# A change to a kernel

A Trainium2 kernel in Tile. Each change is traced through the code before it is run; then its result is given, and at the end why.

## The inputs

From the reference program:

~~~python
kernel_name = 'mk_adaln_ffn_d1_seqx_r2_f89b1b'
~~~

The reference program's inputs, by name, type and shape:

~~~text
x: float32 [8, 1024, 512]
cond_512: float32 [8, 256]
L0_cond_weight: float32 [512, 512]
L0_cond_bias: float32 [512]
L0_cond_affine_w: float32 [512, 256]
L0_cond_affine_b: float32 [512]
L0_ffn_router_w: float32 [64, 512]
L0_ffn_e_bias: float32 [64]
L0_ffn_gate_w: float32 [64, 512, 256]
L0_ffn_up_w: float32 [64, 512, 256]
L0_ffn_down_w: float32 [64, 256, 512]
L0_ffn_sh_gate_w: float32 [512, 1024]
L0_ffn_sh_up_w: float32 [512, 1024]
L0_ffn_sh_down_w: float32 [1024, 512]
~~~

## The kernel

This version passes the check below. Parts that the changes do not touch are left out, as marked.

~~~python
from contextlib import ExitStack
import numpy as np
import concourse.bacc as bacc
import concourse.bass as bass
import concourse.tile as tile
from concourse import mybir
from concourse._compat import with_exitstack
from concourse.bass_utils import run_bass_kernel_spmd
F32 = mybir.dt.float32
F32R = mybir.dt.float32r
I32 = mybir.dt.int32
AF = mybir.ActivationFunctionType
ALU = mybir.AluOpType
AX = mybir.AxisListType
ET = mybir.EngineType
PSUM = bass.MemoryType.PSUM
IOA = bass.IndirectOffsetOnAxis
P = 128
B, L, C = 8, 1024, 512
N = B * L
WD = 256
E, K, H, HS = 64, 8, 256, 1024
G, EPG, TG = 8, 8, 4
TT = 512
NT = N // TT
NB = N // P
KC = C // P
HC = HS // P
QT = 512
NH = E
NP = E
NF = 85
NU = NF + NH // 4 + NP // 2
TBITS = 4
GROUPS = [(b, 1 << b) for b in range(TBITS - 1, -1, -1)]
NX = (1 << TBITS) - 1
NSB = (NU + NX) * 4
NE = NH + NP + NF + NX
NTRASH = 4 * P
BIG = 1.0e30
C_ID, C_TRI, C_CUM, C_ONE, C_IOTA = 0, 128, 256, 320, 448
C_GRP = C_IOTA + NH + NP + NF
C_END = C_GRP + 8
def _consts():
    c = np.zeros((P, C_END), np.float32)
    c[:, C_ID:C_ID + P] = np.eye(P)
    c[:, C_TRI:C_TRI + P] = -np.tril(np.ones((P, P)), -1)
    c[:E, C_CUM:C_CUM + E] = np.triu(np.ones((E, E)))
    c[:, C_ONE:C_ONE + P] = 1.0
    c[:, C_IOTA:C_END] = np.concatenate([np.arange(NH), NH + 2 * np.arange(NP), NH + 2 * NP + 4 * np.arange(NF), 4 * np.arange(8)])[None, :]
    return c
@with_exitstack
def body(ctx, tc, xT, x, condT, wT, vecs, affT, rwT, ebias, wexp, shgu, shdn, cst, out):
    nc = tc.nc
    V, S, PE, GP, SP = nc.vector, nc.scalar, nc.tensor, nc.gpsimd, nc.sync
    def sub(o, a, b):
        V.tensor_tensor(o, a, b, ALU.subtract)
    def split(hi, lo, src):
        S.copy(hi, src)
        sub(lo, src, hi.bitcast(F32))
    y_d = nc.dram_tensor("y_d", [N + NTRASH, C], F32).ap()
    yT_d = nc.dram_tensor("yT_d", [NT, P, KC * TT], F32).ap()
    NR = N // P
    tab_d = nc.dram_tensor("tab_d", [E * NR + 4, 2 * P], F32).ap()
    places = tab_d.rearrange("r (s w) -> (r s) w", w=2)
    pp = ctx.enter_context(tc.tile_pool(name="pp", bufs=1, reuse_waits="tile"))
    cs = pp.tile([P, C_END], F32, name="cs")
    ident = cs[:, C_ID:C_ID + P]
    ones = cs[:, C_ONE:C_ONE + P]
    idr = pp.tile([P, P], F32R, name="idr")
    oner = pp.tile([P, P], F32R, name="oner")
    trir = pp.tile([P, P], F32R, name="trir")
    tokw = pp.tile([P, 2 * NSB], F32, name="tokw")
    slot_tok, slot_w = tokw[:, :NSB].bitcast(I32), tokw[:, NSB:]
    iexp = pp.tile([1, NE], I32, name="iexp")
    tbit = pp.tile([P, 8], I32, name="tbit")
    dctx = ExitStack()
    rctx, cctx = ExitStack(), ExitStack()
    FIRST = dict(xg=8, wg=2, wd=2, gh=1, gl=1, xh=1, xl=1)
    RX, ROC, RXG = 2, 6, 12
    sw = rctx.enter_context(tc.tile_pool(name="sw", bufs=1, side="right", reuse_waits="tile"))
    rp = rctx.enter_context(tc.tile_pool(name="rp", bufs=1, side="right", reuse_waits="tile"))
    yp = dctx.enter_context(tc.tile_pool(name="yp", bufs=6, reuse_waits="tile"))
    hp = dctx.enter_context(tc.tile_pool(name="hp", bufs=2, reuse_waits="tile"))
    psg = dctx.enter_context(tc.tile_pool(name="psg", bufs=3, space=PSUM, reuse_waits="tile"))
    score = rp.tile([P, NB, E], F32, name="score")
    mask = rp.tile([P, NB // 8, E, 8], F32R, name="mask")
    ebb = rp.tile([P, E], F32, name="ebb")
# ... lines 89 to 91 left out
    def gate_up(j, c):
        yh, yl = ys[j]
        pr = []
        for q in range(2):
            p_ = psg.tile([P, TT], F32, name="gu")
            n = 0
            for k in range(KC):
                for w_, y_ in ((guh[c], yh), (guh[c], yl), (gul[c], yh)):
                    PE.matmul(p_, lhsT=w_[:, q * KC + k], rhs=y_[k], start=n == 0, stop=n == 3 * KC - 1)
                    n += 1
            pr.append(p_)
        hb[j, c] = pr
    def hidden(j, c):
        pr = hb[j, c]
        h = hp.tile([P, TT], F32, name="h", bufs=1)
        hh = hp.tile([P, TT], F32R, name="hh")
        hl = hp.tile([P, TT], F32R, name="hl")
        S.activation(h, pr[0], AF.Silu)
        V.tensor_tensor(h, h, pr[1], ALU.mult)
        split(hh, hl, h)
        hb[j, c] = (hh, hl)
    gur = {}
    def fetch_gu(hc, stage, bufs):
        gur[hc] = stage.tile([P, 2 * KC, P], F32, name="gur", bufs=bufs)
        SP.dma_start(gur[hc], shgu[hc])
    def load_gu(hc):
        raw = gur.pop(hc)
        guh[hc] = sw_of(hc).tile([P, 2 * KC, P], F32R, name=f"guh{hc}")
        gul[hc] = sw_of(hc).tile([P, 2 * KC, P], F32R, name=f"gul{hc}")
        split(guh[hc], gul[hc], raw)
    pools = {}
    def sw_of(hc):
        return sw if hc < len(GUA) else pools["swb"]
    NBC = 8
    BURST = 8
    MA = 1
    GUA = (1, 2, 13)
    rank0 = rp.tile([P, NBC, G, G], F32, name="rank0")
    ebase = rp.tile([P, E], F32, name="ebase")
    erow = rp.tile([E, 1], F32, name="erow")
    block = rp.tile([P, P], F32, name="block")
    four = rp.tile([P, P], F32, name="four")
    four0 = rp.tile([P, 1], F32, name="four0")
    V.memset(rank0, 0.0)
    def route_mask(c):
        bs = slice(c * NBC, (c + 1) * NBC)
        sb = rp.tile([P, NBC, E], F32, name="sb")
        e1 = rp.tile([P, NBC, E], F32, name="e1")
        V.tensor_tensor(sb, score[:, bs], ebb.unsqueeze(1).to_broadcast([P, NBC, E]), ALU.add)
        s4 = sb.rearrange("p b (g j) -> p (b g) j", j=EPG)
        e4 = e1.rearrange("p b (g j) -> p (b g) j", j=EPG)
        NG = NBC * G
        m1 = rp.tile([P, NG], F32, name="m1")
        m2 = rp.tile([P, NG], F32, name="m2")
        cn = rp.tile([P, NG], F32, name="cn")
        V.tensor_reduce(m1, s4, axis=AX.X, op=ALU.max)
        yield 1.3
        V.tensor_tensor(e4, s4, m1.unsqueeze(2).to_broadcast([P, NG, EPG]), ALU.is_equal)
        V.tensor_reduce(cn, e4, axis=AX.X, op=ALU.add)
        yield 1.3
        V.scalar_tensor_tensor(e4, e4, -BIG, s4, ALU.mult, ALU.add)
        V.tensor_reduce(m2, e4, axis=AX.X, op=ALU.max)
        yield 1.3
        V.tensor_scalar(cn, cn, 1.5, -BIG, ALU.is_lt, ALU.mult)
        V.tensor_tensor(cn, cn, m1, ALU.add)
        V.tensor_tensor(m2, m2, cn, ALU.max)
        V.tensor_tensor(m1, m1, m2, ALU.add)
        gs = m1.rearrange("p (b g) -> p b g", g=G)
        for g in range(G):
            if g:
                V.tensor_tensor(rank0[:, :, g, :g], gs[:, :, :g], gs[:, :, g:g + 1].to_broadcast([P, NBC, g]), ALU.is_ge)
            if g < G - 1:
                V.tensor_tensor(rank0[:, :, g, g + 1:], gs[:, :, g + 1:], gs[:, :, g:g + 1].to_broadcast([P, NBC, G - 1 - g]), ALU.is_gt)
            if g == 3:
                yield 0.8
        yield 0.8
        V.tensor_reduce(cn, rank0.rearrange("p b g j -> p (b g) j"), axis=AX.X, op=ALU.add)
        V.tensor_scalar(cn, cn, TG - 0.5, -BIG, ALU.is_gt, ALU.mult)
        yield 1
        V.tensor_tensor(s4, s4, cn.unsqueeze(2).to_broadcast([P, NG, EPG]), ALU.add)
        yield 0.7
        v8 = rp.tile([P, NBC, 8], F32, name="v8")
        for b in range(NBC):
            V.max(v8[:, b], sb[:, b])
            V.match_replace(e1[:, b], v8[:, b], sb[:, b], -2.0 * BIG)
            if b == NBC // 2:
                yield 1.2
        yield 1.2
        V.tensor_scalar(mask[:, c].rearrange("p e b -> p b e"), e1, -1.5 * BIG, None, ALU.is_lt)
        yield 0.7
    with ExitStack() as actx:
        wa = actx.enter_context(tc.tile_pool(name="wa", bufs=1, reuse_waits="tile"))
        xa = actx.enter_context(tc.tile_pool(name="xa", bufs=2, reuse_waits="tile"))
        psa = actx.enter_context(tc.tile_pool(name="psa", bufs=1, space=PSUM, reuse_waits="tile"))
        xs, xhl, st = {}, {}, {}
        af = xa.tile([P, 2, C], F32, name="af", tag="yf")
        SP.dma_start(af, affT.rearrange("(k p) o -> p k o", p=P))
        cd = wa.tile([P, 2, B], F32, name="cd")
        S.dma_start(cd, condT.rearrange("(k p) b -> p k b", p=P))
        vc = wa.tile([P, 2, KC], F32, name="vc")
        S.dma_start(vc, vecs)
        wr = xa.tile([P, KC, C], F32, name="wr", tag="yf")
        wv = wT.rearrange("(k p) o -> k p o", p=P)
        def load_x(j):
            xs[j] = [xa.tile([P, TT], F32, name="xr", bufs=6) for _ in range(KC)]
            for k in range(KC):
                SP.dma_start(xs[j][k], xT[j, :, k * TT:(k + 1) * TT])
        xs[0] = [xa.tile([P, TT], F32, name="xr", bufs=6) for _ in range(KC)]
        for k in range(KC):
            SP.dma_start(wr[:, k], wv[k])
            S.dma_start(xs[0][k], xT[0, :, k * TT:(k + 1) * TT])
        rr = wa.tile([P, KC, E], F32, name="rr")
        SP.dma_start(rr, rwT.rearrange("(k p) e -> p k e", p=P))
        SP.dma_start(cs, cst)
        SP.dma_start(ebb, ebias.to_broadcast([P, E]))
        wh = wa.tile([P, KC, C], F32R, name="wh")
        wl = wa.tile([P, KC, C], F32R, name="wl")
        rhl = wa.tile([P, KC, 2, E], F32R, name="rhl")
        dc = wa.tile([P, KC, B], F32, name="dc")
        sty = wa.tile([P, KC, B], F32, name="sty")
        sty2 = wa.tile([P, KC, B], F32, name="sty2")
        w2 = xa.tile([P, KC, C], F32, name="w2", tag="yt")
        def styles():
            ps0 = [psa.tile([P, n, B], F32, name="ps0", tag="py", bufs=3) for n in (1, KC - 1)]
            for m in range(KC):
                for k in range(2):
                    PE.matmul(ps0[m > 0][:, max(m - 1, 0)], lhsT=af[:, k, m * P:(m + 1) * P], rhs=cd[:, k], start=k == 0, stop=k == 1)
            for k in range(KC):
                S.copy(wh[:, k], wr[:, k])
                if k < 2:
                    ks = slice(0, 1) if k == 0 else slice(1, KC)
                    n = ks.stop - ks.start
                    V.scalar_tensor_tensor(sty[:, ks], ps0[k], 1.0 / 16.0, vc[:, 1, ks].unsqueeze(2).to_broadcast([P, n, B]), ALU.mult, ALU.add)
                split_x(0, k)
                sub(wl[:, k], wr[:, k], wh[:, k].bitcast(F32))
                if k == 1:
                    V.tensor_tensor(sty2, sty, sty, ALU.mult)
                GP.tensor_tensor(w2[:, k], wr[:, k], wr[:, k], ALU.mult)
        def demodulation():
            ps1 = psa.tile([P, KC, B], F32, name="psm")
            for m in range(KC):
                for k in range(KC):
                    PE.matmul(ps1[:, m], lhsT=w2[:, k, m * P:(m + 1) * P], rhs=sty2[:, k], start=k == 0, stop=k == KC - 1)
            vv = wa.tile([P, KC, B], F32, name="vv")
            t0 = wa.tile([P, KC, B], F32, name="t0")
            V.tensor_scalar(vv, ps1, 1.0e-8, None, ALU.add)
            S.activation(t0, vv, AF.Sqrt)
            V.reciprocal(dc, t0)
            V.tensor_tensor(t0, dc, dc, ALU.mult)
            V.tensor_tensor(t0, t0, vv, ALU.mult)
            V.tensor_scalar(t0, t0, -0.5, 1.5, ALU.mult, ALU.add)
            V.tensor_tensor(dc, dc, t0, ALU.mult)
        z = xa.tile([P, C], F32, name="z", tag="yt")
        V.memset(z, 0.0)
        for r in range(NTRASH // P):
            SP.dma_start(y_d[N + r * P:N + (r + 1) * P], z)
            SP.dma_start(out[N + r * P:N + (r + 1) * P], z)
        def split_x(j, k):
            b = j * TT // L
            if k == 0:
                xhl[j] = ([], [])
            h = xa.tile([P, TT], F32R, name="xh", bufs=6)
            l = xa.tile([P, TT], F32R, name="xl", bufs=6)
            S.activation(h, xs[j][k], AF.Copy, scale=sty[:, k, b:b + 1])
            V.scalar_tensor_tensor(l, xs[j][k], sty[:, k, b:b + 1], h.bitcast(F32), ALU.mult, ALU.subtract)
            xhl[j][0].append(h)
            xhl[j][1].append(l)
        pys = {}
        def cond_to(j, m):
            if m == 0:
                st[j] = (xa.tile([P, KC, TT], F32, name="yf"), [], [])
            for l_, name in zip(st[j][1:], ("yh", "yl")):
                l_.append(yp.tile([P, TT], F32R, name=name))
            pys[j, m] = psg.tile([P, TT], F32, name="gu") if j == 0 and m == KC - 1 else psa.tile([P, TT], F32, name="py", bufs=3)
        def cond(j, m, k):
            hs, ls = xhl[j]
            for n, (w_, x_) in enumerate(((wh, hs), (wh, ls), (wl, hs))):
                PE.matmul(pys[j, m], lhsT=w_[:, k, m * P:(m + 1) * P], rhs=x_[k], start=k == 0 and n == 0, stop=k == KC - 1 and n == 2)
        def cond_out(j, m):
            b = j * TT // L
            yf, yh, yl = st[j]
            py = pys.pop((j, m))
            S.activation(yf[:, m], py, AF.Identity, bias=vc[:, 0, m:m + 1], scale=dc[:, m, b:b + 1])
            V.tensor_scalar(yf[:, m], yf[:, m], 256.0, -256.0, ALU.min, ALU.max)
            S.copy(yh[m], yf[:, m])
        def cond_lo(j, m):
            yf, yh, yl = st[j]
            sub(yl[m], yf[:, m], yh[m].bitcast(F32))
            rows(j, m)
            if j < NT - 1:
                SP.dma_start(yT_d[j, :, m * TT:(m + 1) * TT], yf[:, m])
        lts = {}
        def logits(j):
            yf, yh, yl = st[j]
            plt = psa.tile([P, TT], F32, name="plt")
            n = 0
            for k in range(KC):
                for y_ in (yh, yl):
                    PE.matmul(plt, lhsT=rhl[:, k].rearrange("p a e -> p (a e)"), rhs=y_[k], start=n == 0, stop=n == 2 * KC - 1)
                    n += 1
            lts[j] = xa.tile([P, TT], F32, name="lt")
            S.copy(lts[j], plt)
        yts = {}
        def rows(j, m):
            if m == 0:
                yts[j] = xa.tile([P, TT // 32, KC, 32], F32, name="yt")
            yt = yts[j]
            V.transpose(yt[:, :, m], st[j][0][:, m].rearrange("p (t a) -> p t a", a=32))
            if m == KC - 1:
                for q in range(4):
                    SP.dma_start(
                        y_d[j * TT:(j + 1) * TT, q * P:(q + 1) * P].rearrange("(t a) c -> a t c", a=32),
                        yt[32 * q:32 * q + 32].rearrange("p t m b -> p t (m b)"),
                    )
        def scores(j):
            plg = psa.tile([P, 4, 2, E], F32, name="psm")
            for s in range(4):
                PE.transpose(plg[:, s].rearrange("p a e -> p (a e)"), lts[j][:, s * P:(s + 1) * P], ident)
            lg = xa.tile([P, 4, E], F32, name="lg")
            S.copy(lg, plg[:, :, 0])
            V.tensor_tensor(lg, lg, plg[:, :, 1], ALU.add)
            S.activation(score[:, 4 * j:4 * j + 4], lg, AF.Sigmoid)
            scored[0] += 4
            del st[j]
            del lts[j]
        def early_masks():
            for c in range(MA):
                while scored[0] < (c + 1) * NBC:
                    yield
                for _ in route_mask(c):
                    yield
        scored = [0]
        mgen = early_masks()
        pat = tokw[:, :8 * P]
        pati = xa.tile([P, 4 * P], I32, name="pati", tag="lt")
        GP.iota(pati, pattern=[[1, 4 * P]], base=N, channel_multiplier=0)
        GP.memset(pat, 0.0)
        V.tensor_copy(pat.rearrange("p (s w) -> p w s", w=2)[:, 0], pati)
        def ramp(n, *args, **kw):
            t = xa.tile([P, N * K // P], I32, name="ramp", tag="lt")
            GP.iota(t[:, :n], *args, **kw)
            return t[:, :n]
        def constants():
            t = xa.tile([P, N * K // P], I32, name="ramp", tag="lt")
            GP.iota(t.rearrange("p (b k) -> p b k", k=K), pattern=[[P, NB], [0, K]], base=0, channel_multiplier=1)
            V.tensor_copy(tokw[:, :2 * N * K // P].rearrange("p (s w) -> p w s", w=2)[:, 0], t)
            V.tensor_copy(ebase, ramp(E, pattern=[[N, E]], base=0, channel_multiplier=0))
            V.tensor_copy(erow, ramp(1, pattern=[[0, 1]], base=-E * NR, channel_multiplier=NR)[:E])
            t = ramp(P, pattern=[[1, P]], base=0, channel_multiplier=0)
            V.tensor_copy(block, t)
            V.tensor_scalar(t, t, 3, None, ALU.bitwise_and)
            V.tensor_copy(four, t)
            t = ramp(1, pattern=[[0, 1]], base=0, channel_multiplier=1)
            V.tensor_scalar(t, t, 3, None, ALU.bitwise_and)
            V.tensor_scalar(four0, t, float(E * NR), None, ALU.add)
        def clear(r):
            SP.dma_start(
                tab_d[:E * NR].rearrange("(p r f) w -> p r (f w)", p=P, f=4)[:, 2 * r:2 * r + 2],
                pat.unsqueeze(1).to_broadcast([P, 2, 8 * P]),
            )
            if r == 0:
                SP.dma_start(tab_d[E * NR:].rearrange("(a r) w -> a (r w)", a=1), pat[0:1])
        with tc.manual_schedule(engines={ET.PE, ET.Activation, ET.DVE}):
            styles()
            load_x(1)
            for m in range(KC):
                cond_to(0, m)
            for k in range(KC):
                if k == KC - 1:
                    for q in range(KC):
                        split_x(1, q)
                    demodulation()
                for m in range(KC):
                    cond(0, m, k)
            for m in range(KC):
                cond_out(0, m)
                if m:
                    cond_lo(0, m - 1)
            V.tensor_copy(idr, ident)
            V.tensor_copy(oner, ones)
            V.tensor_copy(trir, cs[:, C_TRI:C_TRI + P])
            split(rhl[:, :, 0], rhl[:, :, 1], rr)
            for j in range(1, NT):
                more = j + 1 < NT
                if more:
                    load_x(j + 1)
                if j in GUA:
                    fetch_gu(GUA.index(j), xa, 1)
                if 3 <= j < 7:
                    clear(j - 3)
                if j == 9:
                    constants()
                for m in range(KC):
                    cond_to(j, m)
                    for k in range(KC):
                        cond(j, m, k)
                    for k in ((0,), (1,), (), (2, 3))[m] if more else ():
                        split_x(j + 1, k)
                    cond_out(j, m)
                    cond_lo(j - (m == 0), (m - 1) % KC)
                    if m == 1 and j >= 2:
                        scores(j - 2)
                    elif j >= 3 and m % 2 == 0:
                        next(mgen, None)
                logits(j - 1)
                if j in GUA:
                    load_gu(GUA.index(j))
            cond_lo(NT - 1, KC - 1)
            ys[NT - 1] = st[NT - 1][1:]
            gate_up(NT - 1, 0)
            scores(NT - 2)
            hidden(NT - 1, 0)
            logits(NT - 1)
            scores(NT - 1)
            for _ in mgen:
                pass
    wg, wd = [None] * 3, [None] * 3
    gh, gl, dh, dl, hh, hl = ([None] * 2 for _ in range(6))
    xh, xl = [None] * RX, [None] * RX
    hf, oc, xg = [None] * 3, [None] * ROC, [None] * RXG
    pt, po, pg = [None] * 2, [None] * 2, [None] * 4
    kinds = [
        (wg, [P, 2048], F32, "wg"), (wd, [P, 1024], F32, "wd"), (xg, [P, C], F32R, "xg"),
        (gh, [P, 2048], F32R, "gh"), (gl, [P, 2048], F32R, "gl"), (xh, [P, KC, QT], F32R, "xh"), (xl, [P, KC, QT], F32R, "xl"),
        (dh, [P, 1024], F32R, "dh"), (dl, [P, 1024], F32R, "dl"), (hh, [P, 2, QT], F32R, "hh"), (hl, [P, 2, QT], F32R, "hl"),
        (hf, [P, QT], F32, "hf"), (oc, [P, C], F32, "oc"),
    ]
    pkinds = [(pt, [P, KC, P], F32R, "pt"), (pg, [P, QT], F32, "pg"), (po, [P, C], F32, "po")]
    def allot(pool, kinds, most):
        for lst, shape, dt, name in kinds:
            for q in range(min(len(lst), most.get(name, len(lst)) if most else len(lst))):
                if lst[q] is None and (not most or name in most):
                    lst[q] = pool.tile(shape, dt, name=f"{name}{q}")
    class Unit:
        def __init__(self, unit, block, nb, i):
            self.unit, self.block, self.nb, self.i = unit, block, nb, i
            self.kind = {1: 0, 4: 1, 2: 2}[nb]
            self.q, self.xq, self.e = i % 2, i % RX, None
    held = {}
    line = [None]
    def queued(i_):
        i_ = getattr(i_, "ins", i_)
        if line[0] is not None:
            tc.add_manual_dep(i_, line[0].name, mybir.DependencyInfo(mybir.DependencyClass.NoSync, mybir.DependencyReason.DATA), reason="the order of GpSimd's transfers")
        line[0] = i_
        return i_
    def pt_of(g):
        return pt[g % 2 if pt[1] is not None else 0]
    def load(u, a):
        if u.e is None:
            u.e = SP.value_load(iexp[0:1, u.unit:u.unit + 1], min_val=0, max_val=E - 1)
        dst, lo, n = ((wg, 0, 2048), (wd, 2048, 1024))[a]
        src = wexp[bass.ds(u.e, 1), :, lo:lo + n].rearrange("a p f -> p (a f)")
        had = held.get((u.kind, a))
        held[u.kind, a] = u.e
        if had is None:
            SP.dma_start(dst[u.kind], src)
        else:
            SP.dma_start(dst[u.kind], src, cond=u.e != had)
    def gather(u, s, g):
        queued(GP.indirect_dma_start(xg[g % RXG].bitcast(F32), None, y_d, IOA(slot_tok[:, u.block + s:u.block + s + 1], 0)))
    def turn_x(u, s, g):
        for k in range(KC):
            PE.transpose(pt_of(g)[:, k], xg[g % RXG][:, k * P:(k + 1) * P], idr)
    def x_hi(u, s, g):
        S.copy(xh[u.xq][:, :, s * P:(s + 1) * P], pt_of(g).bitcast(F32))
    def x_lo(u, s, g):
        sl = slice(s * P, (s + 1) * P)
        sub(xl[u.xq][:, :, sl], pt_of(g).bitcast(F32), xh[u.xq][:, :, sl].bitcast(F32))
    def w_hi(u, c):
        a, sl = (gh, slice(c * 1024, (c + 1) * 1024)) if c < 2 else (dh, slice(0, 1024))
        S.copy(a[u.q][:, sl], (wg, wg, wd)[c][u.kind][:, sl])
    def w_lo(u, c):
        h_, l_, sl = (gh, gl, slice(c * 1024, (c + 1) * 1024)) if c < 2 else (dh, dl, slice(0, 1024))
        sub(l_[u.q][:, sl], (wg, wg, wd)[c][u.kind][:, sl], h_[u.q][:, sl].bitcast(F32))
    def part(u, o, m, out):
        n, w = 0, u.nb * P
        for k in range(KC):
            c = 1024 * o + k * H + m * P
            for w_, x_ in ((gh, xh), (gh, xl), (gl, xh)):
                PE.matmul(out, lhsT=w_[u.q][:, c:c + P], rhs=x_[u.xq][:, k, :w], start=n == 0, stop=n == 3 * KC - 1)
                n += 1
    def half(u, i, out):
        n = 0
        for k in (0, 1) if i == 0 else (2, 3):
            for x_, w_ in ((xh, gh), (xl, gh), (xh, gl)):
                wv = w_[u.q].rearrange("p (o k h) -> p k o h", o=2, k=KC)
                PE.matmul(out.rearrange("p (o h) -> p o h", o=2), lhsT=x_[u.xq][:, k, :P], rhs=wv[:, k], start=n == 0 and i == 0, stop=n == 5 and i == 1)
                n += 1
    def turn_h(u, f, b):
        for m in range(2):
            PE.transpose(pg[b % 4][:, m * P:(m + 1) * P], hf[f % 3][:, m * P:(m + 1) * P], ident)
    def down_c(u, s, d):
        n = 0
        for k in range(2):
            for h_, w_ in ((hh, dh), (hh, dl), (hl, dh)):
                PE.matmul(po[d % 2], lhsT=h_[u.q][:, k, s * P:(s + 1) * P], rhs=w_[u.q][:, k * C:(k + 1) * C], start=n == 0, stop=n == 5)
                n += 1
    def weigh(u, s, d):
        S.mul(oc[d % ROC], po[d % 2], slot_w[:, u.block + s:u.block + s + 1])
    def scatter(u, s, d):
        i_ = queued(GP.indirect_dma_start(out, IOA(slot_tok[:, u.block + s:u.block + s + 1], 0), oc[d % ROC], None, compute_op=ALU.add))
        u.sent = getattr(u, "sent", [])
        for p in u.sent:
            tc.declare_no_dep(i_, p, reason="a unit's rows differ")
        u.sent.append(i_)
    class Task:
        def __init__(self, eng, dur, lag, due, do, after):
            self.eng, self.dur, self.lag, self.due, self.do = eng, dur, lag, due, do
            self.after = [p for p in after if p is not None]
            self.left, self.then, self.ready, self.start = 0, [], 0.0, None
    DOWN = {1: (-8.5, 1.0), 2: (0.0, 4.2), 4: (3.4, 5.4)}
    TURN = {1: (9.9, 1.0), 2: (1.4, 3.4), 4: (16.6, 0.0)}
    def plan(units):
        tasks, T = [], {}
        def add(key, eng, dur, lag, due, do, *after):
            t = Task(eng, dur, lag, due, do, after)
            T[key] = t
            tasks.append(t)
            return t
        get = T.get
        ng = nb_ = nf_ = nd = 0
        bank, hfs, gts, dns = {}, {}, {}, {}
        last_of = {}
        at = 0.0
        gu_len = {1: 2 * 1.37, 2: 4 * 1.45, 4: 4 * 2.73}
        for n, u in enumerate(units):
            w = u.nb * P
            i, kind = u.i, u.kind
            lw = last_of.get(kind)
            last_of[kind] = i
            due = at
            for a in range(2):
                before = [T[lw, x, 2 if a else c] for x in ("wh", "wl") for c in ((0, 1) if a == 0 else (2,))] if lw is not None else []
                add((i, "load", a), "SP", 0.1, 12.0 if a == 0 else 8.0, due - 22 + 4 * a, lambda u=u, a=a: load(u, a), *before)
            for c in range(2):
                add((i, "wh", c), "ACT", 1.08, 0.15, due - 4.8 + 2.2 * c, lambda u=u, c=c: w_hi(u, c), T[i, "load", 0], get((i - 2, "gu")))
                add((i, "wl", c), "DVE", 1.22, 0.15, due - 3.7 + 2.2 * c, lambda u=u, c=c: w_lo(u, c), T[i, "wh", c], get((i - 2, "gu")))
            xlo = []
            for s in range(u.nb):
                g = ng
                ng += 1
                t0 = due - TURN[u.nb][0] - (u.nb - 1 - s) * TURN[u.nb][1]
                gts[g] = (i, "turn", s)
                add((i, "gather", s), "POOL", 1.3, 4.5, t0 - 9, lambda u=u, s=s, g=g: gather(u, s, g), get(gts.get(g - RXG)))
                add((i, "turn", s), "PE", 0.34, 0.45, t0, lambda u=u, s=s, g=g: turn_x(u, s, g), T[i, "gather", s], get(("xlo", g - 2)))
                add((i, "xh", s), "ACT", 0.62, 0.15, t0 + 0.6, lambda u=u, s=s, g=g: x_hi(u, s, g), T[i, "turn", s], get((i - RX, "gu")))
                xlo.append(add((i, "xl", s), "DVE", 0.69, 0.15, t0 + 1.3, lambda u=u, s=s, g=g: x_lo(u, s, g), T[i, "xh", s], get((i - RX, "gu"))))
                T["xlo", g] = xlo[-1]
            lo = []
            hq = [T[i - 2, "down", s] for s in range(units[n - 2].nb)] if n >= 2 else []
            def wait_bank(b):
                return [bank[b - 4]] if b >= 4 else []
            def wait_hf(f):
                return hfs.get(f - 3, [])
            if u.nb == 1:
                b, f = nb_, nf_
                nb_, nf_ = nb_ + 2, nf_ + 1
                g0 = add((i, "gu0"), "PE", 1.37, 0.1, due, lambda u=u, b=b: half(u, 0, pg[b % 4]), *xlo, T[i, "wl", 0], T[i, "wl", 1], *wait_bank(b))
                g1 = add((i, "gu"), "PE", 1.37, 0.5, due + 1.37, lambda u=u, b=b: half(u, 1, pg[b % 4]), g0)
                si = add((i, "si"), "ACT", 0.37, 0.15, due + 3.0, lambda b=b, f=f: S.activation(hf[f % 3][:, :256], pg[b % 4][:, :256], AF.Silu), g1, *wait_hf(f))
                mu = add((i, "mu"), "DVE", 0.40, 0.15, due + 3.4, lambda b=b, f=f: V.tensor_tensor(hf[f % 3][:, :256], hf[f % 3][:, :256], pg[b % 4][:, 256:], ALU.mult), si)
                bank[b] = mu
                th = add((i, "th"), "PE", 0.3, 0.5, due + 3.9, lambda u=u, f=f, b=b: turn_h(u, f, b + 1), mu, *wait_bank(b + 1))
                o_ = lambda a, u=u: a[u.q][:, :, :P]
                p_ = lambda b=b: pg[(b + 1) % 4][:, :256].rearrange("p (m s) -> p m s", m=2)
                h_ = add((i, "hh"), "ACT", 0.37, 0.15, due + 4.6, lambda o_=o_, p_=p_: S.copy(o_(hh), p_()), th, *hq)
                l_ = add((i, "hl"), "DVE", 0.40, 0.15, due + 5.0, lambda o_=o_, p_=p_: sub(o_(hl), p_(), o_(hh).bitcast(F32)), h_, *hq)
                bank[b + 1] = l_
                hfs[f] = [th]
                lo = [l_]
                ddue = due + 5.6
            elif u.nb == 2:
                b, f = nb_, nf_
                nb_, nf_ = nb_ + 2, nf_ + 1
                prev = []
                for o in range(2):
                    for m in range(2):
                        p = add((i, "gu") if o and m else (i, "gu", o, m), "PE", 1.45, 0.5, due + 1.45 * (2 * o + m),
                                lambda u=u, o=o, m=m, b=b: part(u, o, m, pg[(b + o) % 4][:, m * 256:(m + 1) * 256]),
                                *xlo, T[i, "wl", o], *(wait_bank(b + o) if m == 0 else []), *prev)
                        prev = [p]
                    if o == 0:
                        si = add((i, "si"), "ACT", 0.61, 0.15, due + 3.2, lambda b=b, f=f: S.activation(hf[f % 3], pg[b % 4], AF.Silu), p, *wait_hf(f))
                        bank[b] = si
                mu = add((i, "mu"), "DVE", 0.69, 0.15, due + 6.1, lambda b=b, f=f: V.tensor_tensor(hf[f % 3], hf[f % 3], pg[(b + 1) % 4], ALU.mult), si, p)
# ... lines 578 to 616 left out
            at += gu_len[u.nb] + u.nb * (0.34 + 1.37) + (0.3 if u.nb == 1 else 0)
        return tasks, T
    def arrange(tasks, done=()):
        for t in tasks:
# ... lines 621 to 627 left out
        def finish_(t, end):
            for x in t.then:
                x.left -= 1
                x.ready = max(x.ready, end)
                if x.left == 0 and x.start is None:
                    open_[x.eng].append(x)
# ... lines 634 to 659 left out
        assert all(t.start is not None for t in tasks)
        return order
    units, count = [], [0, 0, 0]
    want = (NH, NP, NF)
# ... lines 664 to 677 left out
    with ExitStack() as bctx:
        pools["swb"] = bctx.enter_context(tc.tile_pool(name="swb", bufs=1, reuse_waits="tile"))
        xb = bctx.enter_context(tc.tile_pool(name="xb", bufs=2, reuse_waits="tile"))
        psb = bctx.enter_context(tc.tile_pool(name="psb", bufs=1, space=PSUM, reuse_waits="tile"))
        sbt = rctx.enter_context(tc.tile_pool(name="sbt", bufs=1, side="right", reuse_waits="tile"))
        psr = rctx.enter_context(tc.tile_pool(name="psr", bufs=1, space=PSUM, side="right", reuse_waits="tile"))
        dnh, dnl = {}, {}
        def fetch_dn(hc):
            gur["d", hc] = xb.tile([P, C], F32, name="dnr", tag="gur")
            SP.dma_start(gur["d", hc], shdn[hc * P:(hc + 1) * P])
        def load_dn(hc):
            raw = gur.pop(("d", hc))
            dnh[hc] = pools["swb"].tile([P, C], F32R, name=f"dnh{hc}")
            dnl[hc] = pools["swb"].tile([P, C], F32R, name=f"dnl{hc}")
            split(dnh[hc], dnl[hc], raw)
        HOP = None
        def route_slots():
            ps = psr.tile([P, 512], F32, name="ps")
            twa = tokw[:, :2 * N * K // P].rearrange("p (c b k w) -> p c b k w", b=8, k=K, w=2)
            burst, landed = [], []
            upto = None
            for c in range(NB // NBC):
                if c >= MA:
                    yield from route_mask(c)
                so = sbt.tile([P, E, 8], F32R, name="so")
                d1 = sbt.tile([P, E, 8], F32, name="d1")
# ... lines 704 to 707 left out
                upto = sbt.tile([P, E], F32R, name="upto", bufs=2)
                V.tensor_copy(upto, so[:, :, 7].bitcast(F32))
                def over():
                    PE.matmul(ps, lhsT=oner, rhs=so.rearrange("p e b -> p (e b)"), start=True, stop=False)
                    PE.matmul(ps, lhsT=trir, rhs=mask[:, c].rearrange("p e b -> p (e b)"), start=False, stop=True)
                later.append(over)
                yield HOP
                sc = rp.tile([P, E, 8], F32, name="sc", tag="sb")
                V.tensor_tensor(sc, ps.rearrange("p (e b) -> p e b", b=8), ebase.unsqueeze(2).to_broadcast([P, E, 8]), ALU.add)
                V.tensor_tensor(sc, sc, mask[:, c].bitcast(F32), ALU.mult)
                yield 1.4
                mv = sc.rearrange("p e b -> p b e")
                p8 = sbt.tile([P, 8, 8], F32, name="p8")
# ... lines 721 to 723 left out
                w8 = sbt.tile([P, 8, 8], F32, name="w8")
                for k in range(K):
                    q = rp.tile([P, 8, E], F32, name="q", tag="e1")
# ... lines 727 to 730 left out
                ws = sbt.tile([P, 8], F32, name="ws")
# ... lines 732 to 736 left out
                ad = sbt.tile([P, 8, K], I32, name="ad", bufs=3)
                V.tensor_scalar(ad, p8, -1.0, None, ALU.add)
                yield 1.0
                for b in range(8):
                    for k in range(K):
                        i_ = GP.indirect_dma_start(places, IOA(ad[:, b, k:k + 1], 0), tw[:, b, k], None)
                        i_ = getattr(i_, "ins", i_)
                        if len(burst) == BURST:
                            landed[:], burst[:] = burst, []
                        for p in landed:
                            tc.add_manual_dep(i_, p.name, mybir.DependencyInfo(mybir.DependencyClass.Sync, mybir.DependencyReason.DATA), reason="bursts of writes")
# ... lines 748 to 753 left out
            ecnt = sbt.tile([E, 8], F32, name="ecnt")
            eci = sbt.tile([E, 4], I32, name="eci")
            ed = sbt.tile([E, E], F32, name="ed", tag="d1")
            V.tensor_tensor(ed, ps[:E, :E], ident[:E, :E], ALU.mult)
            V.tensor_reduce(ecnt[:, 0:1], ed, axis=AX.X, op=ALU.add)
            V.tensor_scalar(ecnt[:, 0:1], ecnt[:, 0:1], float(P - 1), None, ALU.add)
            V.tensor_copy(eci[:, 0:1], ecnt[:, 0:1])
            V.tensor_scalar(eci[:, 0:1], eci[:, 0:1], 7, None, ALU.logical_shift_right)
            V.tensor_scalar(eci[:, 1:2], eci[:, 0:1], 2, None, ALU.logical_shift_right)
            V.tensor_scalar(eci[:, 2:3], eci[:, 0:1], 1, 1, ALU.logical_shift_right, ALU.bitwise_and)
            V.tensor_scalar(eci[:, 3:4], eci[:, 0:1], 1, None, ALU.bitwise_and)
            V.tensor_copy(ecnt[:, 1:4], eci[:, 1:4])
            def cumulate():
                PE.matmul(ps[:E, 1:4], lhsT=cs[:E, C_CUM:C_CUM + E], rhs=ecnt[:, 1:4], start=True, stop=True)
                PE.matmul(ps[:, 4:7], lhsT=ones[:E], rhs=ecnt[:, 1:4], start=True, stop=True)
            later.append(cumulate)
            yield HOP
            ti = sbt.tile([P, 8], I32, name="ti")
            tf = sbt.tile([P, 4], F32, name="tf")
            tb = sbt.tile([P, 8], I32, name="tb")
            gp = sbt.tile([P, 8], F32, name="gp")
# ... lines 775 to 779 left out
            V.tensor_copy(tf[:, 1:2], ti[:, 3:4])
            V.tensor_scalar(ti[:, 4:5], ps[:, 4:5], tf[:, 1:2], float(-NU), ALU.add, ALU.add)
            V.tensor_scalar(ti[:, 5:6], ti[:, 4:5], 0, None, ALU.max)
            yield 1.8
            V.tensor_scalar(tbit[:, TBITS:TBITS + 1], ti[:, 5:6], 1, None, ALU.min)
            for b in range(TBITS - 1, -1, -1):
                V.tensor_scalar(tbit[:, b:b + 1], ti[:, 5:6], b, 1, ALU.logical_shift_right, ALU.bitwise_and)
                V.tensor_scalar(tb[:, b:b + 1], ti[:, 5:6], b + 1, b + 1, ALU.logical_shift_right, ALU.logical_shift_left)
            yield 1.5
# ... lines 789 to 792 left out
            g2 = sbt.tile([E, 8], F32, name="g2")
            ex = sbt.tile([E, NX], F32, name="ex")
# ... lines 795 to 800 left out
            ic = sbt.tile([E, NE], F32, name="ic", tag="so")
# ... lines 802 to 808 left out
            ie = sbt.tile([1, 2, NE], F32, name="ie", tag="d1")
            V.tensor_scalar(ie[:, 0], ps[:1, 192:192 + NE], E - 0.5, -float(E), ALU.is_gt, ALU.mult)
            V.tensor_tensor(ie[:, 1], ie[:, 0], ps[:1, 192:192 + NE], ALU.add)
            V.tensor_scalar(ie[:, 0], ie[:, 1], E - 0.5, -float(E), ALU.is_gt, ALU.mult)
            V.tensor_tensor(ie[:, 1], ie[:, 0], ie[:, 1], ALU.add)
            V.tensor_scalar(iexp, ie[:, 1], float(E - 1), None, ALU.min)
            yield HOP
            lim = sbt.tile([E, 3, 3], F32, name="lim")
            size, ends = (4.0, 2.0, 1.0), (4, 5, 6)
            for r in range(3):
                V.tensor_copy(lim[:, r, 1:2], ecnt[:, ends[r]:ends[r] + 1])
                V.scalar_tensor_tensor(lim[:, r, 0:1], ecnt[:, 1 + r:2 + r], -size[r], ecnt[:, ends[r]:ends[r] + 1], ALU.mult, ALU.add)
                if r == 0:
                    V.tensor_tensor(lim[:, r, 2:3], erow, lim[:, r, 0:1], ALU.subtract)
                else:
                    V.scalar_tensor_tensor(erow, ecnt[:, r:r + 1], size[r - 1], erow, ALU.mult, ALU.add)
                    V.tensor_tensor(lim[:, r, 2:3], erow, lim[:, r, 0:1], ALU.subtract)
            yield 2.0
            for g in range(0, NSB, P):
                n = min(P, NSB - g)
                bk = sbt.tile([E, 2, P], F32, name="bk")
                V.tensor_scalar(bk[:, 0], block[:E], float(g), None, ALU.add)
                m0 = 4 * NU - g
                if m0 < n:
                    V.tensor_copy(bk[:, 0, m0:n].rearrange("e (u f) -> e u f", f=4), ex.unsqueeze(2).to_broadcast([E, NX, 4]))
                    V.tensor_tensor(bk[:, 0, m0:n], bk[:, 0, m0:n], four[:E, m0:n], ALU.add)
                V.tensor_tensor(bk[:, 1], bk[:, 0], four[:E], ALU.subtract)
                inn = sbt.tile([E, 3, P], F32, name="inn", tag="so")
                for r in range(3):
# ... lines 838 to 840 left out
                def row(inn=inn, n=n, g=g // P):
                    for r in range(3):
                        PE.matmul(ps[:n, g:g + 1], lhsT=inn[:, r, :n], rhs=ones[:E, 0:1], start=r == 0, stop=r == 2)
                later.append(row)
                yield HOP
            NG = (NSB + P - 1) // P
            rows_ = sbt.tile([P, NG], I32, name="rows_")
            V.tensor_scalar(rows_[:, :NG - 1], ps[:, :NG - 1], four0, None, ALU.add)
            n = NSB - (NG - 1) * P
            V.tensor_scalar(rows_[:n, NG - 1:], ps[:n, NG - 1:NG], four0[:n], None, ALU.add)
            tg = []
            for pool, t in ((rp, "sb"), (rp, "e1"), (sbt, "d1")):
                two = pool.tile([P, 2, 2 * P], F32, name="tg", tag=t)
                tg += [two[:, 0], two[:, 1]]
            for g in range(NG):
                n = min(P, NSB - g * P)
                GP.indirect_dma_start(tg[g][:n], None, tab_d, IOA(rows_[:n, g:g + 1], 0))
            while len(holding):
                yield HOP
# ... lines 860 to 863 left out
                    def turn(gs_=gs_, w=w, a=a):
                        for g in gs_:
                            n = min(P, NSB - g * P)
                            PE.transpose(ps[:, (g - a) * P:(g - a) * P + n], tg[g][:n].rearrange("b (s w) -> b w s", w=2)[:, w], ident[:n, :n])
# ... lines 868 to 871 left out
        rst = sbt.tile([P, E * 8], F32, name="rst")
# ... lines 873 to 877 left out
        def fetch_y(j, k):
            gur["y", j, k] = xb.tile([P, TT], F32, name="yr", tag="gur")
            SP.dma_start(gur["y", j, k], yT_d[j, :, k * TT:(k + 1) * TT])
        def load_y(j, k):
            yh, yl = ys.setdefault(j, ([], []))
            yh.append(yp.tile([P, TT], F32R, name="yh"))
            yl.append(yp.tile([P, TT], F32R, name="yl"))
            split(yh[k], yl[k], gur.pop(("y", j, k)))
        acc = {}
        def down(j, c):
            hh, hl = hb.pop((j, c))
            if c == 0:
                acc[j] = [psb.tile([P, C], F32, name=f"po{s}") for s in range(4)]
            for s in range(4):
                ts = slice(s * P, (s + 1) * P)
                for n, (h_, w_) in enumerate(((hh, dnh), (hh, dnl), (hl, dnh))):
                    PE.matmul(acc[j][s], lhsT=h_[:, ts], rhs=w_[c], start=c == 0 and n == 0, stop=c == HC - 1 and n == 2)
        begun = []
        def early(*key):
            byname[key].do()
            begun.append(byname[key])
        def early_x(s):
            for q in ("turn", "xh", "xl"):
                early(0, q, s)
        xn = {}
        def fetch_res(j):
            for s in range(4):
                r = j * TT + s * P
                xn[s] = xb.tile([P, C], F32, name="xn", bufs=4)
                SP.dma_start(xn[s], x[r:r + P])
        def finish(j):
            for s in range(4):
                r = j * TT + s * P
                V.tensor_tensor(xn[s], xn[s], acc[j][s], ALU.add)
                SP.dma_start(out[r:r + P], xn[s])
            del acc[j]
        with tc.manual_schedule(engines={ET.PE, ET.SP, ET.Activation, ET.DVE}):
# ... lines 915 to 918 left out
            def fetch(f, g, *a):
                f(*a)
                todo.append((g, a))
            fetch(fetch_dn, load_dn, 0)
            for i, (j, c) in enumerate(steps):
# ... lines 924 to 938 left out
                if i == len(steps) - 4:
                    assert next(rgen, True) is True
                    rctx.close()
                    c0 = cctx.enter_context(tc.tile_pool(name="c0", bufs=1, side="right", reuse_waits="tile"))
                    psc0 = cctx.enter_context(tc.tile_pool(name="psc0", bufs=1, space=PSUM, side="right", reuse_waits="tile"))
# ... lines 944 to 984 left out
    with cctx:
        allot(cctx.enter_context(tc.tile_pool(name="cp", bufs=1, reuse_waits="tile")), kinds, None)
        allot(cctx.enter_context(tc.tile_pool(name="psc", bufs=1, space=PSUM, reuse_waits="tile")), pkinds, None)
# ... lines 988 to 997 left out
_SHAPES = dict(
# ... lines 999 to 1001 left out
def _layout(i):
# ... lines 1003 to 1019 left out
    a["cst"] = _consts()
    return {k: np.ascontiguousarray(v) for k, v in a.items()}
def kernel(**inputs):
    arrays = _layout(inputs)
    nc = bacc.Bacc("TRN2", target_bir_lowering=False, num_devices=1)
    args = []
    for name, shape in _SHAPES.items():
        assert arrays[name].shape == shape, (name, arrays[name].shape)
        args.append(nc.dram_tensor(f"in_{name}", shape, F32, kind="ExternalInput").ap())
    out = nc.dram_tensor("out_0", (N + NTRASH, C), F32, kind="ExternalOutput").ap()
    with tile.TileContext(nc) as tc:
        body(tc, *args, out)
    r = run_bass_kernel_spmd(nc, [{f"in_{k}": v for k, v in arrays.items()}], core_ids=[0])
    return r.results[0]["out_0"][:N].reshape(B, L, C)
~~~

## The check

Each version is built for the chip and then run in the instruction-level simulator with its race detector on. The run must end, and the outputs must be finite and agree with the reference within bounds. A version can fail by a data race, a semaphore race, a deadlock, NaN or inf, wrong values, a read of memory that it has not written, or a refusal by the build. The simulator fills memory that was never written with NaN and refuses most reads of bytes that still belong to an earlier tile. Tile gives a tile its slot at its first write; tiles of one tag take their slots in the order in which the code first writes them, while other ready work may be reordered; a deadlock over slots is found when the kernel is built.

## Change 1, to the kernel above

~~~diff
--- before.py
+++ after.py
@@ -322,28 +322,24 @@
                     yield
         scored = [0]
         mgen = early_masks()
-        pat = tokw[:, :8 * P]
-        pati = xa.tile([P, 4 * P], I32, name="pati", tag="lt")
-        GP.iota(pati, pattern=[[1, 4 * P]], base=N, channel_multiplier=0)
+        pat = tokw[:, :2 * N * K // P]
+        tok = pat.rearrange("p (s w) -> p w s", w=2)[:, 0]
         GP.memset(pat, 0.0)
-        V.tensor_copy(pat.rearrange("p (s w) -> p w s", w=2)[:, 0], pati)
-        def ramp(n, *args, **kw):
-            t = xa.tile([P, N * K // P], I32, name="ramp", tag="lt")
-            GP.iota(t[:, :n], *args, **kw)
-            return t[:, :n]
+        GP.iota(tok.bitcast(I32), pattern=[[1, N * K // P]], base=N, channel_multiplier=0)
+        ini = wa.tile([P, 256], I32, name="ini")
+        GP.iota(ini[:, :P], pattern=[[1, P]], base=0, channel_multiplier=0)
+        GP.iota(ini[:, P:P + E], pattern=[[N, E]], base=0, channel_multiplier=0)
+        GP.iota(ini[:, 200:201], pattern=[[0, 1]], base=-E * NR, channel_multiplier=NR)
+        GP.iota(ini[:, 201:202], pattern=[[0, 1]], base=0, channel_multiplier=1)
         def constants():
-            t = xa.tile([P, N * K // P], I32, name="ramp", tag="lt")
-            GP.iota(t.rearrange("p (b k) -> p b k", k=K), pattern=[[P, NB], [0, K]], base=0, channel_multiplier=1)
-            V.tensor_copy(tokw[:, :2 * N * K // P].rearrange("p (s w) -> p w s", w=2)[:, 0], t)
-            V.tensor_copy(ebase, ramp(E, pattern=[[N, E]], base=0, channel_multiplier=0))
-            V.tensor_copy(erow, ramp(1, pattern=[[0, 1]], base=-E * NR, channel_multiplier=NR)[:E])
-            t = ramp(P, pattern=[[1, P]], base=0, channel_multiplier=0)
-            V.tensor_copy(block, t)
-            V.tensor_scalar(t, t, 3, None, ALU.bitwise_and)
-            V.tensor_copy(four, t)
-            t = ramp(1, pattern=[[0, 1]], base=0, channel_multiplier=1)
-            V.tensor_scalar(t, t, 3, None, ALU.bitwise_and)
-            V.tensor_scalar(four0, t, float(E * NR), None, ALU.add)
+            V.tensor_copy(tok, tok.bitcast(I32))
+            V.tensor_copy(ebase, ini[:, P:P + E])
+            V.tensor_copy(erow, ini[:E, 200:201])
+            V.tensor_copy(block, ini[:, :P])
+            V.tensor_scalar(ini[:, :P], ini[:, :P], 3, None, ALU.bitwise_and)
+            V.tensor_copy(four, ini[:, :P])
+            V.tensor_scalar(ini[:, 201:202], ini[:, 201:202], 3, None, ALU.bitwise_and)
+            V.tensor_scalar(four0, ini[:, 201:202], float(E * NR), None, ALU.add)
         def clear(r):
             SP.dma_start(
                 tab_d[:E * NR].rearrange("(p r f) w -> p r (f w)", p=P, f=4)[:, 2 * r:2 * r + 2],
@@ -377,9 +373,13 @@
                     load_x(j + 1)
                 if j in GUA:
                     fetch_gu(GUA.index(j), xa, 1)
+                if j == 2:
+                    V.tensor_copy(tok, tok.bitcast(I32))
                 if 3 <= j < 7:
                     clear(j - 3)
-                if j == 9:
+                if j == 8:
+                    GP.iota(tok.bitcast(I32).rearrange("p (b k) -> p b k", k=K), pattern=[[P, NB], [0, K]], base=0, channel_multiplier=1)
+                if j == 10:
                     constants()
                 for m in range(KC):
                     cond_to(j, m)
~~~

### Trace

1. The diff, hunk by hunk.
- Hunk 1a: `pat` becomes `tokw[:, :2 * N * K // P]`, with `tok` as its even columns. `pati` goes; `GP.iota` writes int32 straight into `tok.bitcast(I32)`.
- Hunk 1b: `ramp` (pool `xa`, tag `lt`) goes. A new tile `ini` [P, 256] I32 in `wa` receives four iotas.
- Hunk 1c: `constants()` converts `tok` in place and reads `ini` for `ebase`, `erow`, `block`, `four`, `four0`.
- Hunk 2: an in-place conversion of `tok` at j == 2, the token iota into `tok` at j == 8, `constants()` moved from j == 9 to j == 10.

2. Extent of `pat`. 2 * 8192 * 8 // 128 = 1024 = 8 * P, the old width. NU = 85 + 16 + 32 = 133, NX = 15, NSB = 592, so `tokw` has 1184 columns. `tok` is [128, 512] at step 2, columns 0, 2, ..., 1022. In bounds, and `clear` still broadcasts 1024 columns to `[P, 2, 8 * P]`.

3. First fill. `GP.memset(pat, 0.0)` writes columns 0 to 1023, then the iota with `pattern=[[1, 512]], base=N` writes 8192 to 8703 into the even columns: 512 values for 512 elements, as `pati` held. Do two GpSimd writes of the same bytes race? The Trainium skill, GPSIMD Engine Reference, says consecutive Pool instructions are no barrier between Q7 cores, and that core k serves partitions 16k to 16k+15 of every instruction. Both instructions write each partition through the same core, and both name the tile `tokw`, so Tile records a write-after-write dependency. The memset comes first in the code, so the iota's values survive.

4. Legality of the iota output. It is an SBUF operand, int32, element step 2, starting at column 0 of an fp32 tile: 4-byte aligned, partitions from dim 0. The bitcast keeps the element size, so steps and offsets are unchanged. At j == 8 the view `"p (b k) -> p b k"` gives [128, 64, 8] with steps 16 and 2, and `pattern=[[P, NB], [0, K]]` counts 64 × 8. Whether the builder accepts a bitcast of a stepped view, or a stepped iota output, the Trainium skill does not say; no hardware rule is broken by these operands.

5. In-place conversion, `V.tensor_copy(tok, tok.bitcast(I32))`. Input and output have the same start, step and count. The Trainium skill, VectorE: DVE Perf Modes, warns that a single-source op whose output partially overlaps its input goes wrong in the two-port mode, because port 1 writes the second half while port 0 reads the first. Here the overlap is exact: port 0 reads and writes elements 0 to 255, port 1 elements 256 to 511, and each element is read before its own result is written. The largest value, 8703, is below 2^24, so the fp32 conversion is exact.

6. The loop, j from 1 to 15.
- j = 1: nothing touches `tokw`.
- j = 2: `tok` goes from int 8192..8703 to float. Odd columns stay 0.0.
- j = 3 to 6: `clear(0)` to `clear(3)` read `pat` by DMA into `tab_d`, rows 2r:2r+2 of 8; `clear(0)` also reads `pat[0:1]`.
- j = 8: the iota writes 128 * b + p as int32, from 0 to 128 * 63 + 127 = 8191.
- j = 10: `constants()` converts those to float.
- j = 15: `tokw` holds what the old `constants()` left.
Each iota is followed by exactly one conversion, so float bits are never reread as integers.

7. Can the j == 8 iota overwrite `pat` while a `clear` DMA still reads it? Issue order on SP says nothing about completion. The iota writes `tokw` after those reads in the code, so Tile adds a write-after-read wait on the DMAs' completion. Likewise the clears wait on the j == 2 copy, which waits on the first iota, and the j == 10 copy waits on the second. `manual_schedule` lists PE, Activation and DVE only; GpSimd stays free, held by these data edges.

8. Could those edges form a cycle? The DVE copy at j == 2 needs the memset and the first iota, which need nothing but the slot of `tokw`. The copy at j == 10 needs the second iota, which needs the clears, which need DVE's j == 2 copy. GpSimd's neighbours are the four `w2` squarings in `styles()`, which depend on the `wr` loads and on a `yt` slot shared with `z`, whose four-trip DMAs need only `V.memset(z, 0.0)`. Every edge points backward in the code. The chain ends.

9. Who writes `ini` before it is read? Written: columns 0:128, 128:192, 200 and 201, all 128 partitions. Read: `ini[:, P:P + E]` = 128:192, `ini[:E, 200:201]`, `ini[:, :P]`, `ini[:, 201:202]`. Columns 192:200 and 202:256 are neither written nor read. Byte offsets 800 and 804 are 4-byte aligned.

10. Values in `constants()`. `ebase` gets e * 8192, at most 516096. `erow` gets -4096 + 64 * p for p < 64. `block` copies 0..127 before `bitwise_and` masks the same columns; the mask is a write after that read on the same tile, and `four` then reads the masked values, both ordered by Tile's dependencies. `four0` is (p & 3) + 4096. All match the removed lines.

11. Is j == 10 early enough? `early_masks` runs `route_mask(0)` inside the loop, and besides its own scratch tiles it uses `score`, `ebb`, `rank0` and `mask` only. The printed readers of `ebase`, `erow`, `block`, `four`, `four0` and `twa` are in `route_slots`, after the loop. `ini` lives in `wa`, open until `actx` closes. Parts of `route_slots` are left out; they receive the same contents as before.

12. Removed waits. `pati` and five `ramp` tiles took slots of tag `lt` (bufs 2) and waited for releases of `lts`. Only `lts[j]` remain: `logits(j - 1)` writes at the end of trip j, and `scores(j - 2)` frees the previous one at m == 1. In the tail `scores(14)` precedes `logits(15)`. At most two are live. No data ordering rested on the removed slot waits.

13. Space. `lt` stays 2 KiB per slot, since `lts[j]` is [P, 512] fp32. `wa` grows by 1024 bytes per partition. Approximate sum in KiB during this phase: `pp` 3.2 + 1.5 + 4.6 + 0.7 = 10; `sw` 3 × 8 = 24; `rp` 16 + 16 + 4 + 2 + about 2.6 = 40.6; `yp` 24; `hp` 10; `wa` 16 + 2 + 1 + 1 + about 1 = 21; `xa` 16 (`yf`) + 12 (`xr`) + 16 (`yt`) + 24 (`xh`, `xl`) + 4 (`gur`) + 4 (`lt`) + 2 (`lg`) = 78. That is about 207.6 against roughly 208 usable, within 5 KiB.

14. In bytes, unpadded. `cs` 669 × 4 = 2676, correcting the 3.2 above; `pp` = 2676 + 1536 + 4736 + 912 + 32 = 9892. `sw` 24576. `rp` = 16384 + 16384 + 256 + 2048 + 256 + 4 + 512 + 512 + 4 + 4096 + 768 + 256 = 41480. `yp` 24576, `hp` 10240. `wa` = 64 + 32 + 1024 + 16384 + 2048 + 640 + 1024 = 21216. `xa` 79872. Total 211852 against about 212,800: a little under 1,000 bytes spare. Rounding `cs`, `erow` and `four0` up to 32 bytes costs under 100. It fits; lines 89 to 91 are left out and are not counted.

15. Weighing. No race, unwritten read, cycle or value change follows from the printed lines. The remaining risks are at the build: the thin SBUF margin of step 14, then the stepped bitcast operands of steps 4 and 5. The riskiest new access is the j == 8 iota over bytes that `clear` reads, closed by its place after `if 3 <= j < 7: clear(j - 3)` on the tracked tile `tokw`. The version is expected to pass.

Verdict before the run: it passes the check (chance of passing: 72 in 100).

### Result

The version passed the check. It also gave the right result on a Trainium2 chip.

## Why change 1 passed

A near version read memory that it had not written, or went out of bounds:

~~~text
RuntimeError: Attempt to read data for sbuf tensor ini_142 (id: 39) accessed memory that's partially uninitialized
~~~

From that version to this one:

~~~diff
--- before.py
+++ after.py
@@ -327,5 +327,4 @@
         GP.memset(pat, 0.0)
         GP.iota(tok.bitcast(I32), pattern=[[1, N * K // P]], base=N, channel_multiplier=0)
-        V.tensor_copy(tok, tok.bitcast(I32))
         ini = wa.tile([P, 256], I32, name="ini")
         GP.iota(ini[:, :P], pattern=[[1, P]], base=0, channel_multiplier=0)
@@ -338,6 +337,7 @@
             V.tensor_copy(erow, ini[:E, 200:201])
             V.tensor_copy(block, ini[:, :P])
-            V.tensor_scalar(ini, ini, 3, None, ALU.bitwise_and)
+            V.tensor_scalar(ini[:, :P], ini[:, :P], 3, None, ALU.bitwise_and)
             V.tensor_copy(four, ini[:, :P])
+            V.tensor_scalar(ini[:, 201:202], ini[:, 201:202], 3, None, ALU.bitwise_and)
             V.tensor_scalar(four0, ini[:, 201:202], float(E * NR), None, ALU.add)
         def clear(r):
@@ -374,4 +374,6 @@
                 if j in GUA:
                     fetch_gu(GUA.index(j), xa, 1)
+                if j == 2:
+                    V.tensor_copy(tok, tok.bitcast(I32))
                 if 3 <= j < 7:
                     clear(j - 3)
~~~

The change is most exposed at the new tile `ini`, which has 256 columns but is only partly filled. The four iotas write columns 0:128, 128:192, 200 and 201, which is 194 columns. Columns 192:200 and 202:256, 62 in all, are never written. The check refuses a read of memory that the kernel has not written, so every read in `constants()` must stay inside the written ranges. The code does so: the two masks are `V.tensor_scalar(ini[:, :P], ini[:, :P], 3, None, ALU.bitwise_and)` and the same on `ini[:, 201:202]`, and the copies read `ini[:, P:P + E]`, `ini[:E, 200:201]` and `ini[:, :P]`.

The near version masked the whole tile at once with `V.tensor_scalar(ini, ini, 3, None, ALU.bitwise_and)`. Its input covers all 256 columns, the 62 unwritten ones included. The message names `ini_142` as "partially uninitialized"; it names no instruction, but this is the one line of that version that reads `ini` beyond the written ranges. The rule comes from the message and the check. The old `ramp` returned `t[:, :n]`, exactly the span its iota wrote, which protected the earlier masks. On a chip the extra columns feed no later read, so likely no harm (not run).

The trace in hindsight. Step 9 decided it, matching every read of `ini` to a written range. The counts of steps 12 and 14 stand: four calls of `ramp` and the tile of that name allocated directly in `constants()` make five, and the sum of `wa` is 21216. Two asides are false, without effect on the verdict. Step 12 says that `pati` waited for releases of `lts`, but `pati` was the first tile written of tag `lt`, before any `lts`. Step 8 speaks of a `yt` slot shared with `z`, but the tag has two slots and `z` and `w2` are its first two tiles, so `w2` does not wait for `z`. Steps 11 and 14 rested on left-out lines. The result settles the SBUF margin and the stepped bitcast operands of steps 4 and 5.

To carry over. When several small constants are packed into one wider scratch tile, list the columns written and check that every later operand, in-place masks included, is sliced to those columns rather than naming the whole tile.
